# A change to a kernel

A Trainium2 kernel in raw Bass. Each change is traced through the code before it is run; then its result is given, and at the end why.

## The inputs

From the reference program:

~~~python
kernel_name = 'mk_adaln_d1_jaxref_r8_2581e8'
~~~

The reference program's inputs, by name, type and shape:

~~~text
L0_attn_x: float32 [16, 512, 128]
L0_attn_Wq: float32 [128, 128]
L0_attn_bq: float32 [128]
L0_attn_Wk: float32 [128, 128]
L0_attn_bk: float32 [128]
L0_attn_Wv: float32 [128, 128]
L0_attn_bv: float32 [128]
L0_attn_Wo: float32 [128, 128]
L0_attn_bo: float32 [128]
L0_attn_ln_g: float32 [128]
L0_attn_ln_b: float32 [128]
L0_ffn_router_w: float32 [128, 8]
L0_ffn_w_in: float32 [8, 128, 128]
L0_ffn_b_in: float32 [8, 128]
L0_ffn_w_out: float32 [8, 128, 128]
L0_ffn_b_out: float32 [8, 128]
L0_c: float32 [16, 128]
L0_wmod: float32 [128, 768]
~~~

## The kernel

This version passes the check below. Parts that the changes do not touch are left out, as marked.

~~~python
from contextlib import ExitStack
import concourse.bass as bass
from concourse import mybir
F32 = mybir.dt.float32
F32R = mybir.dt.float32r
ALU = mybir.AluOpType
ACT = mybir.ActivationFunctionType
AX = mybir.AxisListType
P = 128
LN_EPS = 1e-5
GATE_MIN = 0.25
HEAD_DIM = 8
DMA = 16
def adaln_block(nc, x, Wq, bq, Wk, bk, Wv, bv, Wo, bo, ln_g, ln_b, router_w, w_in, b_in, w_out, b_out, c, wmod, out, gate_scratch, route_scratch):
    NB, NTOK, C = x.shape
    T = NTOK // P
    NE = router_w.shape[1]
    HEADS = C // HEAD_DIM
    NMOD = wmod.shape[1] // C
    ROW = 32
    U = 4
    ON_POOL = (1, 3)
    PARTS = 4
# ... lines 24 to 26 left out
    with ExitStack() as ctx:
        def sb(name, shape, dt=F32):
            return ctx.enter_context(nc.sbuf_tensor(name, shape, dt))
        def sem(name):
            return ctx.enter_context(nc.semaphore(name))
        ident = sb("ident", [P, P])
        ones_col = sb("ones_col", [P, 1])
        neg_half = sb("neg_half", [P, T])
        blockmask = sb("blockmask", [P, P])
        w_nat = sb("w_nat", [P, 4, P])
        wqv_hi = sb("wqv_hi", [P, 2, P], F32R)
        wqv_lo = sb("wqv_lo", [P, 2, P], F32R)
        wk_hi = sb("wk_hi", [P, P], F32R)
        wk_lo = sb("wk_lo", [P, P], F32R)
        woT = sb("woT", [P, P])
        wo_gain = sb("wo_gain", [P, P])
        NROW = NE + 3
        rows = sb("rows", [NROW, P])
        cols = sb("cols", [P, NROW])
        bo_bc = sb("bo_bc", [NB, P])
        bv_mask = sb("bv_mask", [P, P])
        bq_ld = sb("bq_ld", [33, P])
        bq_tmp = sb("bq_tmp", [33, P], F32R)
        bq_pad = sb("bq_pad", [P, P], F32R)
        bq_ones = sb("bq_ones", [P, P], F32R)
        bq_ones32 = sb("bq_ones32", [P, P])
        rw = sb("rw", [P, NE])
        win = sb("win", [P, NE, P])
        win_hi = sb("win_hi", [P, NE, P], F32R)
        win_lo = sb("win_lo", [P, NE, P], F32R)
        wout = sb("wout", [P, NE, P])
        bout_ld = sb("bout_ld", [2 * NE, P])
        bout_hi = sb("bout_hi", [P, P], F32R)
        bout_lo = sb("bout_lo", [P, P], F32R)
        c_sb = sb("c_sb", [NB, P])
        silu_c = sb("silu_c", [NB, P])
        silu_cT = sb("silu_cT", [P, NB])
        wmod_sb = sb("wmod_sb", [P, NMOD, P])
        modT = sb("modT", [P, NB, 5])
        gsign_b = sb("gsign_b", [P, NB])
        gabs_b = sb("gabs_b", [P, NB])
        gsign_a = sb("gsign_a", [NB, P])
        gabs_a = sb("gabs_a", [NB, P])
        ga_rows = sb("ga_rows", [NB, 2, P])
        lnb_bc = sb("lnb_bc", [P, NB])
        attn_const = sb("attn_const", [NB, P])
# ... lines 73 to 120 left out
        top2 = sb("top2", [P, T, 8])
# ... lines 122 to 129 left out
        gate2 = sb("gate2", [P, T, P])
# ... lines 131 to 136 left out
        pH = ctx.enter_context(nc.psum_tensor("pH", [P, 2, NTOK], F32))
        pC = ctx.enter_context(nc.psum_tensor("pC", [P, NTOK], F32))
        pY = ctx.enter_context(nc.psum_tensor("pY", [P, NTOK], F32))
        pB = ctx.enter_context(nc.psum_tensor("pB", [P, NTOK], F32))
        pQV = ctx.enter_context(nc.psum_tensor("pQV", [P, T, 2, P], F32))
        pA = ctx.enter_context(nc.psum_tensor("pA", [P, NTOK], F32))
        pQV_flat = pQV[:, :, :, :].rearrange("p t w c -> p (t w c)")
        pQT = pQV_flat[:, 0:NTOK]
        pS = pC[:, 0:P]
        pSSQ = pB[:, T * NE:T * NE + T]
        q_view = pQV[:, :, 0, :].rearrange("p t (h d) -> p t h d", d=HEAD_DIM)
        s = {n: sem(n) for n in (
            "x_loaded loads_a loads_b const_set const_ready silu_ready tr_w tr_small cols_ready w_hi_ready prep_w mm_mod prep_mod "
            "mm_const rows_ready gates_stored gates_loaded prep_v prep_b prep_c  "
            "st1_done mv1_done ve1_done rstd1_ready xn1_ready "
            "hT_done modA_ready h_ready hhi_ready hlo_ready kT_done kmax_done kbmax_done kshift_ready ek_exp kinv_ready qv_done qmax_done qs_ready v_ready "
            "eq_ready qsum_done qinv_ready qn_ready ekT_done ek_ready qT_done qT_ready state_done s1_done s2_done smean_done s_ready out_done "
# ... lines 154 to 157 left out
        ).split() + [f"part{j}_{half}" for j in range(PARTS) for half in range(2)]}
        def w(eng, name, value):
            if not (isinstance(value, int) and value <= 0):
                eng.wait_ge(s[name], value)
        def weighed(b, e):
            if e < 0:
                b, e = b - 1, e + NE
            mine = [i for i in range(NE) if (i in ON_POOL) == (e in ON_POOL)]
            return "vp_done" if e in ON_POOL else "v_done", len(mine) * b + mine.index(e) + 1
        LOADS_A = 12
        LOADS_B = 7
        N_FULL = NB - 4
        def run(eng, step):
            for b in (-4, -3, -2, -1, 0):
                step(b, b % 2)
            with eng.Fori(1, N_FULL - 2, 2) as i:
                step(i, 1)
                step(i + 1, 0)
            for b in range(N_FULL - 1, NB + 1):
                step(b, b % 2)
        def has(b, stage):
            return not isinstance(b, int) or 0 <= b + stage < NB
        block = ctx.enter_context(nc.Block())
        @block.sync
        def _(sp):
            sp.dma_start(x_all[:, 0, :, :], x_v[0]).then_inc(s["x_loaded"], DMA)
            def spread_mod_gates():
                sp.wait_ge(s["rows_ready"], 3)
                sp.dma_start(gate_scratch, ga_rows[:, :, :].rearrange("b w c -> b (w c)")).then_inc(s["gates_stored"], DMA)
                sp.wait_ge(s["gates_stored"], DMA)
                sp.dma_start(gates[:, :, :, :].rearrange("p b w c -> p (b w c)"),
                             gate_scratch.rearrange("(a b) n -> a (b n)", a=1).to_broadcast([P, NB * 2 * P])).then_inc(s["gates_loaded"], DMA)
            def step(b, par):
                nxt = (par + 1) % 2
                if has(b, 5):
                    sp.wait_ge(s["x_loaded"], DMA * (b + 5))
                    sp.dma_start(x_all[:, b + 5, :, :], x_v[b + 5]).then_inc(s["x_loaded"], DMA)
                if isinstance(b, int) and b == -3:
                    spread_mod_gates()
                if has(b, -1):
                    sp.wait_ge(s["out_ready"], b)
                    sp.dma_start(out_v[b - 1], x_all[:, b - 1, :, :]).then_inc(s["stored"], DMA)
                if has(b, 1):
                    sp.wait_ge(s["gf_ready"], b + 2)
                    sp.dma_start(route_scratch[nxt], gate_rows[ROW:ROW + NE, :]).then_inc(s["row_stored"], DMA)
                    sp.wait_ge(s["row_stored"], DMA * (b + 2))
                    for j in range(PARTS):
                        es = slice(j * NE // PARTS, (j + 1) * NE // PARTS)
                        sp.dma_start(gate_bc[:, nxt, es, :].rearrange("p e n -> p (e n)"),
                                     route_scratch[nxt, es, :].rearrange("(a e) n -> a (e n)", a=1).to_broadcast([P, NE // PARTS * NTOK])
                                     ).then_inc(s[f"part{j}_{nxt}"], DMA)
            run(sp, step)
            sp.wait_ge(s["stored"], DMA * NB)
        @block.gpsimd
        def _(pool):
            pool.memset(ident[:, :], 0.0).then_inc(s["const_set"], 1)
            pool.memset(blockmask[:, :], 1.0).then_inc(s["const_set"], 1)
            pool.memset(neg_half[:, :], -0.5)
            pool.memset(ones_col[:, :], 1.0)
            pool.memset(gate2[:, :, :], 0.0)
            pool.memset(top2[:, :, :], 3.0e38).then_inc(s["const_set"], 1)
            pool.wait_ge(s["const_set"], 1)
            pool.affine_select(out=ident[:, :], in_=ident[:, :], compare_op=ALU.not_equal, fill=1.0, base=0,
                               pattern=[[-1, P]], channel_multiplier=1).then_inc(s["const_ready"], 1)
            pool.wait_ge(s["const_set"], 2)
            bm = blockmask[:, :].rearrange("p (h d) -> p h d", d=HEAD_DIM)
            pool.affine_select(out=bm, in_=bm, compare_op=ALU.is_ge, fill=0.0, base=0,
                               pattern=[[-HEAD_DIM, HEADS], [0, HEAD_DIM]], channel_multiplier=1).then_inc(s["const_set"], 1)
            pool.wait_ge(s["const_set"], 4)
            pool.affine_select(out=bm, in_=bm, compare_op=ALU.is_ge, fill=0.0, base=HEAD_DIM - 1,
                               pattern=[[HEAD_DIM, HEADS], [0, HEAD_DIM]], channel_multiplier=-1).then_inc(s["const_ready"], 1)
            def rstd_L(n):
                pool.wait_ge(s["ve1_done"], n + 1)
                pool.tensor_tensor(rstd1[:, :], ve1[:, :], neg_half[:, :], ALU.pow).then_inc(s["rstd1_ready"], 1)
            def mod_A(n):
                pool.tensor_copy(modA[:, :], modT[:, n, 0:2]).then_inc(s["modA_ready"], 1)
            def mod_B(n, par):
                w(pool, "h2hi_ready", n - 1)
                pool.tensor_copy(modB[:, par, :], modT[:, n, 2:4]).then_inc(s["modB_ready"], 1)
            def mod_G(b, par):
                w(pool, "yg_ready", b - 1)
                pool.tensor_copy(modG[:, par, :], modT[:, b, 4:5]).then_inc(s["modG_ready"], 1)
            def gated_const(n):
                pool.tensor_tensor(x_all[:, n, :, :], x_all[:, n, :, :],
                                   gates[:, n, 1, :].unsqueeze(1).to_broadcast([P, T, P]), ALU.add).then_inc(s["xg_ready"], 1)
                pool.tensor_tensor(wog[:, :], wo_gain[:, :], gates[:, n, 0, :], ALU.mult).then_inc(s["wog_ready"], 1)
            def rstd_O(n):
                pool.wait_ge(s["veo_done"], n + 1)
                pool.tensor_tensor(rstd_o[:, :], ve_o[:, :], neg_half[:, :], ALU.pow).then_inc(s["rstdo_ready"], 1)
            def h2_low(n, par):
                pool.wait_ge(s["h2hi_ready"], n + 1)
                pool.tensor_tensor(h2_lo[:, par, :], h2[:, :], h2_hi[:, par, :].bitcast(F32), ALU.subtract).then_inc(s["h2lo_ready"], 1)
            def weigh(b, par, e):
                pool.wait_ge(s["gelu_done"], NE * b + e + 1)
                pool.wait_ge(s[f"part{e * PARTS // NE}_{par}"], DMA // 2 * (b + 2 - par))
                w(pool, "mm2_done", NE * b + e - U + 1)
                pool.tensor_tensor(v[:, e % U, :], u[:, e % U, :], gate_bc[:, par, e, :], ALU.mult).then_inc(s["vp_done"], 1)
            def rstd_B(n):
                pool.wait_ge(s["ve2_done"], n + 1)
                pool.tensor_tensor(rstd2[:, :], ve2[:, :], neg_half[:, :], ALU.pow).then_inc(s["rstd2_ready"], 1)
            def step(b, par):
                Y, M, B, A2, A1, L = (has(b, k) for k in range(-1, 5))
                nxt = (par + 1) % 2
                if isinstance(b, int) and b == -3:
                    pool.wait_ge(s["prep_mod"], 5)
                if isinstance(b, int) and b == -2:
                    pool.wait_ge(s["gates_loaded"], DMA)
                    pool.wait_ge(s["prep_c"], 1)
                if B:
                    mod_B(b + 1, nxt)
                if M:
                    mod_G(b, par)
                if A1:
                    mod_A(b + 3)
                if L:
                    rstd_L(b + 4)
                if A2:
                    gated_const(b + 2)
                if M:
                    weigh(b, par, 1)
                if B:
                    h2_low(b + 1, nxt)
                if M:
                    weigh(b, par, 3)
                if A2:
                    rstd_O(b + 2)
                    rstd_B(b + 2)
            run(pool, step)
        @block.scalar
        def _(act):
            la, lb = s["loads_a"], s["loads_b"]
            act.dma_start(c_sb[:, :], c).then_inc(la, DMA)
            act.dma_start(wmod_sb[:, :, :], wmod.rearrange("k (j c) -> k j c", j=NMOD)).then_inc(la, DMA)
            for j, wt in enumerate((Wq, Wv, Wk, Wo)):
                act.dma_start(w_nat[:, j, :], wt).then_inc(la, DMA)
            act.dma_start(rows[0:NE, :], b_in).then_inc(la, DMA)
            for j, r in enumerate((bk, ln_g, ln_b)):
                act.dma_start(rows[NE + j:NE + j + 1, :], r.rearrange("(a n) -> a n", a=1)).then_inc(la, DMA)
            act.dma_start(bo_bc[:, :], bo.rearrange("(a n) -> a n", a=1).to_broadcast([NB, P])).then_inc(la, DMA)
            act.dma_start(bv_mask[:, :], bv.rearrange("(a n) -> a n", a=1).to_broadcast([P, P])).then_inc(la, DMA)
            act.dma_start(bq_ld[0:1, :], bq.rearrange("(a n) -> a n", a=1)).then_inc(lb, DMA)
            act.dma_start(bq_ld[32:33, :], bq.rearrange("(a n) -> a n", a=1)).then_inc(lb, DMA)
            act.dma_start(rw[:, :], router_w).then_inc(lb, DMA)
            act.dma_start(win[:, :, :], w_in.rearrange("e d h -> d e h")).then_inc(lb, DMA)
            act.dma_start(wout[:, :, :], w_out.rearrange("e h d -> h e d")).then_inc(lb, DMA)
            act.dma_start(bout_ld[0:NE, :], b_out).then_inc(lb, DMA)
            act.dma_start(bout_ld[NE:2 * NE, :], b_out).then_inc(lb, DMA)
            act.wait_ge(la, DMA * LOADS_A)
            act.activation(silu_c[:, :], c_sb[:, :], ACT.Silu).then_inc(s["silu_ready"], 1)
            act.wait_ge(s["tr_w"], 4)
            act.activation(wqv_hi[:, :, :].rearrange("p a c -> p (a c)"), pQT[:, 0:2 * P], ACT.Copy).then_inc(s["w_hi_ready"], 1)
            act.activation(wk_hi[:, :], pQT[:, 2 * P:3 * P], ACT.Copy).then_inc(s["w_hi_ready"], 1)
            act.activation(woT[:, :], pQT[:, 3 * P:4 * P], ACT.Copy).then_inc(s["w_hi_ready"], 1)
            act.wait_ge(lb, DMA * LOADS_B)
            act.activation(win_hi[:, :, :], win[:, :, :], ACT.Copy).then_inc(s["w_hi_ready"], 1)
            def h_evac(n):
                act.wait_ge(s["hT_done"], n + 1)
                act.wait_ge(s["modA_ready"], n + 1)
                act.activation(h[:, :], pA[:, :], ACT.Identity, bias=modA[:, 1:2], scale=modA[:, 0:1]).then_inc(s["h_ready"], 1)
                act.activation(h_hi[:, :], pA[:, :], ACT.Identity, bias=modA[:, 1:2], scale=modA[:, 0:1]).then_inc(s["hhi_ready"], 1)
            def h2_evac(n, par):
                act.wait_ge(s["h2T_done"], n + 1)
                act.wait_ge(s["modB_ready"], n + 1)
                w(act, "h2lo_ready", n)
                act.activation(h2[:, :], pB[:, :], ACT.Identity, bias=modB[:, par, 1:2], scale=modB[:, par, 0:1]).then_inc(s["h2_ready"], 1)
                act.activation(h2_hi[:, par, :], pB[:, :], ACT.Identity, bias=modB[:, par, 1:2], scale=modB[:, par, 0:1]).then_inc(s["h2hi_ready"], 1)
            def exp_k(n):
                act.wait_ge(s["kshift_ready"], n + 1)
                act.activation(ekT[:, :], pA[:, :], ACT.Exp, bias=kshift[:, 0:1], accum_out=ksum[:, :]).then_inc(s["ek_exp"], 1)
            def exp_q(n):
                act.wait_ge(s["qs_ready"], n + 1)
# ... lines 329 to 332 left out
            def ek_evac(n):
                act.wait_ge(s["ekT_done"], n + 1)
                act.activation(ek[:, :, :].rearrange("p t c -> p (t c)"), pA[:, :], ACT.Copy).then_inc(s["ek_ready"], 1)
            def qT_evac(n):
                act.wait_ge(s["qT_done"], n + 1)
                act.activation(qT[:, :], pQT, ACT.Copy).then_inc(s["qT_ready"], 1)
            def v_evac(n):
                act.wait_ge(s["qs_ready"], n + 1)
                act.activation(v_sb[:, :, :], pQV[:, :, 1, :], ACT.Copy).then_inc(s["v_ready"], 1)
            def outT_evac(n):
                act.wait_ge(s["out_done"], n + 1)
                act.activation(sq[:, :], pC[:, :], ACT.Square).then_inc(s["sq_ready"], 1)
                act.activation(outT[:, :], pC[:, :], ACT.Copy).then_inc(s["outT_ready"], 1)
            def gateT_evac(n, par):
                act.wait_ge(s["gateT_done"], n + 1)
                w(act, "row_stored", DMA * n)
                act.activation(gate_rows[ROW:ROW + NE, :], pB[ROW:ROW + NE, :], ACT.Copy).then_inc(s["gf_ready"], 1)
                act.activation(gateT[:, par, :], pB[:, :], ACT.Copy).then_inc(s["gateT_ready"], 1)
            def gelu(b, e):
                act.wait_ge(s["mm1_done"], NE * b + e + 1)
                w(act, *weighed(b, e - U))
                act.activation(u[:, e % U, :], pH[:, e % 2, :], ACT.Gelu_apprx_tanh, bias=cols[:, e:e + 1]).then_inc(s["gelu_done"], 1)
            def y_gate(b, par):
                act.wait_ge(s["mm2_done"], NE * (b + 1))
                act.wait_ge(s["modG_ready"], b + 1)
                act.activation(yg[:, :], pY[:, :], ACT.Copy, scale=modG[:, par, 0:1]).then_inc(s["yg_ready"], 1)
            def step(b, par):
                Y, M, B, A2, A1, L = (has(b, k) for k in range(-1, 5))
                nxt = (par + 1) % 2
                if M:
                    gelu(b, 0)
                if A1:
                    h_evac(b + 3)
                if B:
                    h2_evac(b + 1, nxt)
                if M:
                    gelu(b, 1)
                if Y:
                    y_gate(b - 1, nxt)
                if M:
                    gelu(b, 2)
                if A2:
                    outT_evac(b + 2)
                if M:
                    gelu(b, 3)
                if B:
                    exp_router(b + 1)
                if A1:
                    exp_k(b + 3)
                    exp_q(b + 3)
                    v_evac(b + 3)
                if M:
                    gelu(b, 4)
                    gelu(b, 5)
                if B:
                    gateT_evac(b + 1, nxt)
                if A1:
                    ek_evac(b + 3)
                if M:
                    gelu(b, 6)
                    gelu(b, 7)
                if A1:
                    qT_evac(b + 3)
            run(act, step)
        @block.tensor
        def _(pe):
            mm = pe.matmul
            pe.wait_ge(s["const_ready"], 1)
            pe.wait_ge(s["loads_a"], DMA * LOADS_A)
            for j in range(4):
                pe.transpose(pQT[:, j * P:(j + 1) * P], w_nat[:, j, :], ident[:, :]).then_inc(s["tr_w"], 1)
            pe.transpose(pA[:, 0:NROW], rows[:, :], ident[0:NROW, 0:NROW]).then_inc(s["tr_small"], 1)
            pe.wait_ge(s["silu_ready"], 1)
            pe.transpose(pH[:, 0, 0:NB], silu_c[:, :], ident[0:NB, 0:NB]).then_inc(s["tr_small"], 1)
            pe.wait_ge(s["cols_ready"], 3)
            for i, j in enumerate((1, 0, 4, 3, 5)):
                mm(pB[:, i * NB:(i + 1) * NB], wmod_sb[:, j, :], silu_cT[:, :], start=True, stop=True)
            mm(pY[0:NB, 0:P], silu_cT[:, :], wmod_sb[:, 2, :], start=True, stop=True)
            pe.wait_ge(s["w_hi_ready"], 3)
            mm(pY[0:NB, P:2 * P], lnb_bc[:, :], woT[:, :], start=True, stop=True).then_inc(s["mm_mod"], 1)
            pe.wait_ge(s["prep_w"], 7)
            def hT(n):
                pe.wait_ge(s["xn1_ready"], T * (n + 1))
                w(pe, "ek_ready", n)
# ... lines 417 to 419 left out
            def kT(n):
                pe.wait_ge(s["hlo_ready"], n + 1)
                mm(pA[:, :], wk_hi[:, :], h_hi[:, :], start=True, stop=False)
                mm(pA[:, :], wk_lo[:, :], h_hi[:, :], start=False, stop=False)
                mm(pA[:, :], wk_hi[:, :], h_lo[:, :], start=False, stop=True).then_inc(s["kT_done"], 1)
            def qv(n):
                w(pe, "qT_ready", n)
# ... lines 427 to 515 left out
            def step(b, par):
                Y, M, B, A2, A1, L = (has(b, k) for k in range(-1, 5))
                nxt = (par + 1) % 2
                if M:
                    hidden(b, par, 0)
                if Y:
                    combine(b - 1, nxt, 6)
                if A1:
                    hT(b + 3)
                if B:
                    h2T(b + 1)
                if M:
                    hidden(b, par, 1)
                if Y:
                    combine(b - 1, nxt, 7)
                if A2:
                    state(b + 2)
                if M:
                    hidden(b, par, 2)
                if B:
                    logits(b + 1)
                if A1:
                    kT(b + 3)
                if M:
                    combine(b, par, 0)
                if A2:
                    attend(b + 2)
                if M:
                    hidden(b, par, 3)
                if A1:
                    qv(b + 3)
                if M:
                    combine(b, par, 1)
                    hidden(b, par, 4)
                if A2:
                    ssq(b + 2)
                    project(b + 2)
                if M:
                    combine(b, par, 2)
                if Y:
                    y_turn(b - 1)
                if M:
                    hidden(b, par, 5)
                    combine(b, par, 3)
                if A1:
                    ek_back(b + 3)
                if B:
                    gate_turn(b + 1)
                if M:
                    hidden(b, par, 6)
                    combine(b, par, 4)
                    hidden(b, par, 7)
                if A1:
                    q_turn(b + 3)
                if M:
                    combine(b, par, 5)
            run(pe, step)
        @block.vector
        def _(dve):
            dve.memset(bq_pad[:, :].bitcast(F32), 0.0)
            dve.memset(bq_ones32[:, :], 0.0)
            dve.memset(bout_hi[:, :].bitcast(F32), 0.0)
            dve.memset(bout_lo[:, :].bitcast(F32), 0.0).then_inc(s["prep_v"], 1)
            dve.wait_ge(s["prep_v"], 1)
            dve.memset(bq_ones32[0:1, :], 1.0)
            dve.memset(bq_ones32[32:33, :], 1.0).then_inc(s["prep_v"], 1)
            dve.wait_ge(s["prep_v"], 2)
            dve.tensor_copy(bq_ones[:, :], bq_ones32[:, :]).then_inc(s["prep_w"], 1)
            dve.wait_ge(s["tr_small"], 1)
            dve.tensor_copy(cols[:, :], pA[:, 0:NROW]).then_inc(s["cols_ready"], 1)
            dve.wait_ge(s["cols_ready"], 1)
            dve.tensor_copy(lnb_bc[:, :], cols[:, NE + 2:NE + 3].to_broadcast([P, NB])).then_inc(s["cols_ready"], 1)
            dve.wait_ge(s["tr_small"], 2)
            dve.tensor_copy(silu_cT[:, :], pH[:, 0, 0:NB]).then_inc(s["cols_ready"], 1)
            dve.wait_ge(s["w_hi_ready"], 3)
            dve.tensor_tensor(wqv_lo[:, :, :].rearrange("p a c -> p (a c)"), pQT[:, 0:2 * P],
                              wqv_hi[:, :, :].rearrange("p a c -> p (a c)").bitcast(F32), ALU.subtract).then_inc(s["prep_w"], 1)
            dve.tensor_tensor(wk_lo[:, :], pQT[:, 2 * P:3 * P], wk_hi[:, :].bitcast(F32), ALU.subtract).then_inc(s["prep_w"], 1)
            dve.tensor_scalar(wo_gain[:, :], woT[:, :], cols[:, NE + 1:NE + 2], None, ALU.mult).then_inc(s["prep_c"], 1)
            dve.wait_ge(s["mm_mod"], 1)
            pmod = pB[:, 0:5 * NB].rearrange("p (i b) -> p i b", b=NB)
            for i, plus in enumerate((1.0, 0.0, 1.0, 0.0)):
                dve.tensor_scalar(modT[:, :, i], pmod[:, i, :], plus, None, ALU.add).then_inc(s["prep_mod"], 1)
            def hold_gate(sign, mag, src, dst, done):
                dve.tensor_scalar(sign, src, 0.0, 2.0, ALU.is_ge, ALU.mult)
                dve.tensor_copy(mag, src).then_inc(s["prep_v"], 1)
                hold_gate.count += 1
                dve.wait_ge(s["prep_v"], hold_gate.count)
                dve.scalar_tensor_tensor(out=mag, in0=mag, scalar=-1.0, in1=src, op0=ALU.mult, op1=ALU.max).then_inc(s["prep_v"], 1)
                hold_gate.count += 1
                dve.wait_ge(s["prep_v"], hold_gate.count)
                dve.tensor_scalar(mag, mag, GATE_MIN, None, ALU.max).then_inc(s["prep_v"], 1)
                hold_gate.count += 1
                dve.wait_ge(s["prep_v"], hold_gate.count)
                dve.scalar_tensor_tensor(out=dst, in0=sign, scalar=-1.0, in1=mag, op0=ALU.add, op1=ALU.mult).then_inc(s[done], 1)
            hold_gate.count = 2
            hold_gate(gsign_b[:, :], gabs_b[:, :], pmod[:, 4, :], modT[:, :, 4], "prep_mod")
            hold_gate(gsign_a[:, :], gabs_a[:, :], pY[0:NB, 0:P], ga_rows[:, 0, :], "rows_ready")
            dve.tensor_tensor(attn_const[:, :], pY[0:NB, P:2 * P], bo_bc[:, :], ALU.add).then_inc(s["rows_ready"], 1)
            dve.wait_ge(s["rows_ready"], 2)
            dve.tensor_tensor(ga_rows[:, 1, :], ga_rows[:, 0, :], attn_const[:, :], ALU.mult).then_inc(s["rows_ready"], 1)
            dve.wait_ge(s["const_ready"], 2)
            dve.wait_ge(s["loads_a"], DMA * LOADS_A)
            dve.tensor_tensor(bv_mask[:, :], bv_mask[:, :], blockmask[:, :], ALU.mult).then_inc(s["prep_b"], 1)
            dve.wait_ge(s["loads_b"], DMA * LOADS_B)
            dve.tensor_copy(bq_pad[0:1, :], bq_ld[0:1, :]).then_inc(s["prep_w"], 1)
            dve.tensor_copy(bq_tmp[32:33, :], bq_ld[32:33, :])
            dve.tensor_copy(bout_hi[0:2 * NE, :], bout_ld[:, :]).then_inc(s["prep_v"], 1)
            dve.wait_ge(s["prep_v"], hold_gate.count + 1)
            dve.tensor_tensor(bq_pad[32:33, :], bq_ld[32:33, :], bq_tmp[32:33, :].bitcast(F32), ALU.subtract).then_inc(s["prep_w"], 1)
            dve.tensor_tensor(bout_lo[0:2 * NE, :], bout_ld[:, :], bout_hi[0:2 * NE, :].bitcast(F32), ALU.subtract).then_inc(s["prep_w"], 1)
            dve.wait_ge(s["w_hi_ready"], 4)
            dve.tensor_tensor(win_lo[:, :, :], win[:, :, :], win_hi[:, :, :].bitcast(F32), ALU.subtract).then_inc(s["prep_w"], 1)
            dve.wait_ge(s["prep_b"], 1)
            def x_here(n):
                dve.wait_ge(s["x_loaded"], DMA * (n + 1))
            def ln1_stats(n):
                for t in range(T):
                    dve.bn_stats(st1[:, t, :], x_all[:, n, t, :]).then_inc(s["st1_done"], 1)
            def ln1_stats_here(n):
                dve.wait_ge(s["st1_done"], T * n + T)
            def ln1_var(n):
                for t in range(T):
                    dve.bn_aggr(mv1[:, t, :], st1[:, t, :]).then_inc(s["mv1_done"], 1)
                dve.wait_ge(s["mv1_done"], T * n + T)
                dve.tensor_scalar(ve1[:, :], mv1[:, :, 1], LN_EPS, None, ALU.add).then_inc(s["ve1_done"], 1)
            def ln1_apply(n):
                dve.wait_ge(s["rstd1_ready"], n + 1)
                w(dve, "hT_done", n)
                for t in range(T):
                    dve.tensor_scalar(xn1[:, t, :], x_all[:, n, t, :], mv1[:, t, 0:1], rstd1[:, t:t + 1],
                                      ALU.subtract, ALU.mult).then_inc(s["xn1_ready"], 1)
            def h_low(n):
                dve.wait_ge(s["hhi_ready"], n + 1)
                dve.tensor_tensor(h_lo[:, :], h[:, :], h_hi[:, :].bitcast(F32), ALU.subtract).then_inc(s["hlo_ready"], 1)
            def k_max(n):
                dve.wait_ge(s["kT_done"], n + 1)
                dve.tensor_reduce(kmax[:, :], pA[:, :], AX.X, ALU.max).then_inc(s["kmax_done"], 1)
                dve.wait_ge(s["kmax_done"], n + 1)
                dve.tensor_tensor(kbmax[:, :], kmax[:, :], cols[:, NE:NE + 1], ALU.add).then_inc(s["kbmax_done"], 1)
                dve.wait_ge(s["kbmax_done"], n + 1)
                dve.tensor_tensor(kshift[:, :], cols[:, NE:NE + 1], kbmax[:, :], ALU.subtract).then_inc(s["kshift_ready"], 1)
            def q_shift(n):
                dve.wait_ge(s["qv_done"], n + 1)
                dve.tensor_reduce(qmax[:, :].rearrange("p (t h) -> p t h", t=T), q_view, AX.X, ALU.max).then_inc(s["qmax_done"], 1)
                dve.wait_ge(s["qmax_done"], n + 1)
                dve.tensor_tensor(qs[:, :, :].rearrange("p (t h) d -> p t h d", t=T), q_view,
                                  qmax[:, :].rearrange("p (t h) -> p t h", t=T).unsqueeze(3).to_broadcast([P, T, HEADS, HEAD_DIM]),
                                  ALU.subtract).then_inc(s["qs_ready"], 1)
            def q_sum(n):
                dve.wait_ge(s["eq_ready"], n + 1)
                dve.tensor_reduce(qsum[:, :], eq[:, :, :], AX.X, ALU.add).then_inc(s["qsum_done"], 1)
                dve.wait_ge(s["qsum_done"], n + 1)
                dve.reciprocal(qinv[:, :], qsum[:, :]).then_inc(s["qinv_ready"], 1)
            def q_norm(n):
                dve.wait_ge(s["qinv_ready"], n + 1)
                dve.tensor_tensor(qn[:, :, :], eq[:, :, :], qinv[:, :].unsqueeze(2).to_broadcast([P, T * HEADS, HEAD_DIM]),
                                   ALU.mult).then_inc(s["qn_ready"], 1)
            def k_inv(n):
                dve.wait_ge(s["ek_exp"], n + 1)
# ... lines 676 to 758 left out
            def step(b, par):
                Y, M, B, A2, A1, L = (has(b, k) for k in range(-1, 5))
                nxt = (par + 1) % 2
                if L:
                    x_here(b + 4)
                if Y:
                    weigh(b - 1, nxt, 7)
                if L:
                    ln1_stats(b + 4)
                    ln1_stats_here(b + 4)
                if A1:
                    h_low(b + 3)
                if L:
                    ln1_var(b + 4)
                if M:
                    weigh(b, par, 0)
                if A2:
                    state_out(b + 2)
                if L:
                    ln1_apply(b + 4)
                if B:
                    route(b + 1)
                if A1:
                    k_max(b + 3)
                if M:
                    weigh(b, par, 2)
                if A1:
                    q_shift(b + 3)
                if A2:
                    out_var(b + 2)
                if B:
                    gates_out(b + 1)
                if A2:
                    residual1(b + 2)
                    x1_here(b + 2)
                if Y:
                    residual2(b - 1)
                if A1:
                    k_inv(b + 3)
                if M:
                    weigh(b, par, 4)
                if A2:
                    ln2_stats(b + 2)
                    ln2_stats_here(b + 2)
                if A1:
                    q_sum(b + 3)
                    q_norm(b + 3)
                if A2:
                    ln2_var(b + 2)
                if M:
                    weigh(b, par, 5)
                    weigh(b, par, 6)
                if A2:
                    ln2_apply(b + 2)
            run(dve, step)
_INS = ["L0_attn_x", "L0_attn_Wq", "L0_attn_bq", "L0_attn_Wk", "L0_attn_bk", "L0_attn_Wv", "L0_attn_bv", "L0_attn_Wo",
        "L0_attn_bo", "L0_attn_ln_g", "L0_attn_ln_b", "L0_ffn_router_w", "L0_ffn_w_in", "L0_ffn_b_in", "L0_ffn_w_out",
        "L0_ffn_b_out", "L0_c", "L0_wmod"]
def kernel(**inputs):
# ... lines 818 to 822 left out
    for name in _INS:
        a = np.ascontiguousarray(inputs[name])
        arrays[f"in_{name}"] = a
        args.append(nc.dram_tensor(f"in_{name}", a.shape, mybir.dt.from_np(a.dtype), kind="ExternalInput").ap())
    x_shape = arrays["in_L0_attn_x"].shape
    out = nc.dram_tensor("out", x_shape, F32, kind="ExternalOutput").ap()
    gate_scratch = nc.dram_tensor("gate_scratch", (x_shape[0], 2 * P), F32, kind="Internal").ap()
    route_scratch = nc.dram_tensor("route_scratch", (2, arrays["in_L0_ffn_router_w"].shape[1], 4 * P), F32, kind="Internal").ap()
# ... lines 831 to 834 left out
~~~

## The check

Each version is built for the chip and then run in the instruction-level simulator with its race detector on. The run must end, and the outputs must be finite and agree with the reference within bounds. A version can fail by a data race, a semaphore race, a deadlock, NaN or inf, wrong values, a read of memory that it has not written, or a refusal by the build. The simulator fills memory that was never written with NaN and refuses most reads of bytes that still belong to an earlier tile. The race detector takes semaphore waits and drains, with what follows from them, as order. Queue order serves between TensorE's matmuls and transposes, except in the row-tile case below; on another engine it does not order a compute instruction's write after an earlier compute instruction's read, whatever the distance. It also counts as data races, when nothing orders them, two engines on one PSUM bank and 32-partition quadrant, reads included; two matmuls from different row tiles of one tiling mode into one bank and quadrant; and two Pool instructions in which different Q7 cores both read or both write the same 16 partitions, the cores being counted from each operand's start partition. A wait on an engine's compute instruction covers its earlier compute instructions. Most reads of SBUF or PSUM bytes last written under another tensor's name are refused, padding included.

## Change 1, to the kernel above

~~~diff
--- before.py
+++ after.py
@@ -146,8 +146,9 @@
         pSSQ = pB[:, T * NE:T * NE + T]
         q_view = pQV[:, :, 0, :].rearrange("p t (h d) -> p t h d", d=HEAD_DIM)
         s = {n: sem(n) for n in (
-            "x_loaded loads_a loads_b const_set const_ready silu_ready tr_w tr_small cols_ready w_hi_ready prep_w mm_mod prep_mod "
-            "mm_const rows_ready gates_stored gates_loaded prep_v prep_b prep_c  "
+            "x_loaded c_loaded w_loaded rows_loaded bias_loaded experts_loaded const_set const_ready bq_set silu_ready tr_silu tr_w tr_rows siluT_ready cols_ready "
+            "w_hi_ready attn_w_ready wo_gain_ready bv_ready mm_mod mm_ga prep_mod gate_steps ga_ready gates_stored gates_loaded "
+            "win_hi_ready bout_hi_ready expert_w_ready "
             "st1_done mv1_done ve1_done rstd1_ready xn1_ready "
             "hT_done modA_ready h_ready hhi_ready hlo_ready kT_done kmax_done kbmax_done kshift_ready ek_exp kinv_ready qv_done qmax_done qs_ready v_ready "
             "eq_ready qsum_done qinv_ready qn_ready ekT_done ek_ready qT_done qT_ready state_done s1_done s2_done smean_done s_ready out_done "
@@ -164,12 +165,12 @@
                 b, e = b - 1, e + NE
             mine = [i for i in range(NE) if (i in ON_POOL) == (e in ON_POOL)]
             return "vp_done" if e in ON_POOL else "v_done", len(mine) * b + mine.index(e) + 1
-        LOADS_A = 12
-        LOADS_B = 7
         N_FULL = NB - 4
-        def run(eng, step):
+        def run(eng, step, after={}):
             for b in (-4, -3, -2, -1, 0):
                 step(b, b % 2)
+                if b in after:
+                    after[b]()
             with eng.Fori(1, N_FULL - 2, 2) as i:
                 step(i, 1)
                 step(i + 1, 0)
@@ -181,8 +182,10 @@
         @block.sync
         def _(sp):
             sp.dma_start(x_all[:, 0, :, :], x_v[0]).then_inc(s["x_loaded"], DMA)
+            for j, wt in enumerate((Wq, Wv, Wk, Wo)):
+                sp.dma_start(w_nat[:, j, :], wt).then_inc(s["w_loaded"], DMA)
             def spread_mod_gates():
-                sp.wait_ge(s["rows_ready"], 3)
+                sp.wait_ge(s["ga_ready"], 3)
                 sp.dma_start(gate_scratch, ga_rows[:, :, :].rearrange("b w c -> b (w c)")).then_inc(s["gates_stored"], DMA)
                 sp.wait_ge(s["gates_stored"], DMA)
                 sp.dma_start(gates[:, :, :, :].rearrange("p b w c -> p (b w c)"),
@@ -211,21 +214,22 @@
         @block.gpsimd
         def _(pool):
             pool.memset(ident[:, :], 0.0).then_inc(s["const_set"], 1)
-            pool.memset(blockmask[:, :], 1.0).then_inc(s["const_set"], 1)
             pool.memset(neg_half[:, :], -0.5)
             pool.memset(ones_col[:, :], 1.0)
-            pool.memset(gate2[:, :, :], 0.0)
-            pool.memset(top2[:, :, :], 3.0e38).then_inc(s["const_set"], 1)
             pool.wait_ge(s["const_set"], 1)
             pool.affine_select(out=ident[:, :], in_=ident[:, :], compare_op=ALU.not_equal, fill=1.0, base=0,
                                pattern=[[-1, P]], channel_multiplier=1).then_inc(s["const_ready"], 1)
-            pool.wait_ge(s["const_set"], 2)
-            bm = blockmask[:, :].rearrange("p (h d) -> p h d", d=HEAD_DIM)
-            pool.affine_select(out=bm, in_=bm, compare_op=ALU.is_ge, fill=0.0, base=0,
-                               pattern=[[-HEAD_DIM, HEADS], [0, HEAD_DIM]], channel_multiplier=1).then_inc(s["const_set"], 1)
-            pool.wait_ge(s["const_set"], 4)
-            pool.affine_select(out=bm, in_=bm, compare_op=ALU.is_ge, fill=0.0, base=HEAD_DIM - 1,
-                               pattern=[[HEAD_DIM, HEADS], [0, HEAD_DIM]], channel_multiplier=-1).then_inc(s["const_ready"], 1)
+            def masks():
+                pool.memset(blockmask[:, :], 1.0).then_inc(s["const_set"], 1)
+                pool.wait_ge(s["const_set"], 2)
+                bm = blockmask[:, :].rearrange("p (h d) -> p h d", d=HEAD_DIM)
+                pool.affine_select(out=bm, in_=bm, compare_op=ALU.is_ge, fill=0.0, base=0,
+                                   pattern=[[-HEAD_DIM, HEADS], [0, HEAD_DIM]], channel_multiplier=1).then_inc(s["const_set"], 1)
+                pool.wait_ge(s["const_set"], 3)
+                pool.affine_select(out=bm, in_=bm, compare_op=ALU.is_ge, fill=0.0, base=HEAD_DIM - 1,
+                                   pattern=[[HEAD_DIM, HEADS], [0, HEAD_DIM]], channel_multiplier=-1).then_inc(s["const_ready"], 1)
+                pool.memset(gate2[:, :, :], 0.0)
+                pool.memset(top2[:, :, :], 3.0e38).then_inc(s["const_ready"], 1)
             def rstd_L(n):
                 pool.wait_ge(s["ve1_done"], n + 1)
                 pool.tensor_tensor(rstd1[:, :], ve1[:, :], neg_half[:, :], ALU.pow).then_inc(s["rstd1_ready"], 1)
@@ -259,10 +263,12 @@
                 Y, M, B, A2, A1, L = (has(b, k) for k in range(-1, 5))
                 nxt = (par + 1) % 2
                 if isinstance(b, int) and b == -3:
-                    pool.wait_ge(s["prep_mod"], 5)
+                    pool.wait_ge(s["prep_mod"], 4)
                 if isinstance(b, int) and b == -2:
                     pool.wait_ge(s["gates_loaded"], DMA)
-                    pool.wait_ge(s["prep_c"], 1)
+                    pool.wait_ge(s["wo_gain_ready"], 1)
+                if isinstance(b, int) and b == 0:
+                    pool.wait_ge(s["prep_mod"], 5)
                 if B:
                     mod_B(b + 1, nxt)
                 if M:
@@ -282,34 +288,32 @@
                 if A2:
                     rstd_O(b + 2)
                     rstd_B(b + 2)
-            run(pool, step)
+            run(pool, step, after={-4: masks})
         @block.scalar
         def _(act):
-            la, lb = s["loads_a"], s["loads_b"]
-            act.dma_start(c_sb[:, :], c).then_inc(la, DMA)
-            act.dma_start(wmod_sb[:, :, :], wmod.rearrange("k (j c) -> k j c", j=NMOD)).then_inc(la, DMA)
-            for j, wt in enumerate((Wq, Wv, Wk, Wo)):
-                act.dma_start(w_nat[:, j, :], wt).then_inc(la, DMA)
-            act.dma_start(rows[0:NE, :], b_in).then_inc(la, DMA)
+            act.dma_start(c_sb[:, :], c).then_inc(s["c_loaded"], DMA)
+            act.dma_start(wmod_sb[:, :, :], wmod.rearrange("k (j c) -> k j c", j=NMOD)).then_inc(s["c_loaded"], DMA)
+            act.dma_start(rows[0:NE, :], b_in).then_inc(s["rows_loaded"], DMA)
             for j, r in enumerate((bk, ln_g, ln_b)):
-                act.dma_start(rows[NE + j:NE + j + 1, :], r.rearrange("(a n) -> a n", a=1)).then_inc(la, DMA)
-            act.dma_start(bo_bc[:, :], bo.rearrange("(a n) -> a n", a=1).to_broadcast([NB, P])).then_inc(la, DMA)
-            act.dma_start(bv_mask[:, :], bv.rearrange("(a n) -> a n", a=1).to_broadcast([P, P])).then_inc(la, DMA)
-            act.dma_start(bq_ld[0:1, :], bq.rearrange("(a n) -> a n", a=1)).then_inc(lb, DMA)
-            act.dma_start(bq_ld[32:33, :], bq.rearrange("(a n) -> a n", a=1)).then_inc(lb, DMA)
-            act.dma_start(rw[:, :], router_w).then_inc(lb, DMA)
-            act.dma_start(win[:, :, :], w_in.rearrange("e d h -> d e h")).then_inc(lb, DMA)
-            act.dma_start(wout[:, :, :], w_out.rearrange("e h d -> h e d")).then_inc(lb, DMA)
-            act.dma_start(bout_ld[0:NE, :], b_out).then_inc(lb, DMA)
-            act.dma_start(bout_ld[NE:2 * NE, :], b_out).then_inc(lb, DMA)
-            act.wait_ge(la, DMA * LOADS_A)
+                act.dma_start(rows[NE + j:NE + j + 1, :], r.rearrange("(a n) -> a n", a=1)).then_inc(s["rows_loaded"], DMA)
+            for row in (0, 32):
+                act.dma_start(bq_ld[row:row + 1, :], bq.rearrange("(a n) -> a n", a=1)).then_inc(s["bias_loaded"], DMA)
+            act.dma_start(bo_bc[:, :], bo.rearrange("(a n) -> a n", a=1).to_broadcast([NB, P])).then_inc(s["bias_loaded"], DMA)
+            act.dma_start(bv_mask[:, :], bv.rearrange("(a n) -> a n", a=1).to_broadcast([P, P])).then_inc(s["bias_loaded"], DMA)
+            act.dma_start(rw[:, :], router_w).then_inc(s["experts_loaded"], DMA)
+            act.dma_start(win[:, :, :], w_in.rearrange("e d h -> d e h")).then_inc(s["experts_loaded"], DMA)
+            act.dma_start(wout[:, :, :], w_out.rearrange("e h d -> h e d")).then_inc(s["experts_loaded"], DMA)
+            for row in (0, NE):
+                act.dma_start(bout_ld[row:row + NE, :], b_out).then_inc(s["experts_loaded"], DMA)
+            act.wait_ge(s["c_loaded"], DMA * 2)
             act.activation(silu_c[:, :], c_sb[:, :], ACT.Silu).then_inc(s["silu_ready"], 1)
             act.wait_ge(s["tr_w"], 4)
             act.activation(wqv_hi[:, :, :].rearrange("p a c -> p (a c)"), pQT[:, 0:2 * P], ACT.Copy).then_inc(s["w_hi_ready"], 1)
             act.activation(wk_hi[:, :], pQT[:, 2 * P:3 * P], ACT.Copy).then_inc(s["w_hi_ready"], 1)
             act.activation(woT[:, :], pQT[:, 3 * P:4 * P], ACT.Copy).then_inc(s["w_hi_ready"], 1)
-            act.wait_ge(lb, DMA * LOADS_B)
-            act.activation(win_hi[:, :, :], win[:, :, :], ACT.Copy).then_inc(s["w_hi_ready"], 1)
+            def expert_parts():
+                act.wait_ge(s["experts_loaded"], DMA * 5)
+                act.activation(win_hi[:, :, :], win[:, :, :], ACT.Copy).then_inc(s["win_hi_ready"], 1)
             def h_evac(n):
                 act.wait_ge(s["hT_done"], n + 1)
                 act.wait_ge(s["modA_ready"], n + 1)
@@ -393,24 +397,30 @@
                     gelu(b, 7)
                 if A1:
                     qT_evac(b + 3)
-            run(act, step)
+            run(act, step, after={-3: expert_parts})
         @block.tensor
         def _(pe):
             mm = pe.matmul
             pe.wait_ge(s["const_ready"], 1)
-            pe.wait_ge(s["loads_a"], DMA * LOADS_A)
+            pe.wait_ge(s["silu_ready"], 1)
+            pe.transpose(pH[:, 0, 0:NB], silu_c[:, :], ident[0:NB, 0:NB]).then_inc(s["tr_silu"], 1)
+            pe.wait_ge(s["w_loaded"], DMA * 4)
             for j in range(4):
                 pe.transpose(pQT[:, j * P:(j + 1) * P], w_nat[:, j, :], ident[:, :]).then_inc(s["tr_w"], 1)
-            pe.transpose(pA[:, 0:NROW], rows[:, :], ident[0:NROW, 0:NROW]).then_inc(s["tr_small"], 1)
-            pe.wait_ge(s["silu_ready"], 1)
-            pe.transpose(pH[:, 0, 0:NB], silu_c[:, :], ident[0:NB, 0:NB]).then_inc(s["tr_small"], 1)
-            pe.wait_ge(s["cols_ready"], 3)
+            pe.wait_ge(s["rows_loaded"], DMA * 4)
+            pe.transpose(pC[:, 0:NROW], rows[:, :], ident[0:NROW, 0:NROW]).then_inc(s["tr_rows"], 1)
+            pe.wait_ge(s["siluT_ready"], 1)
             for i, j in enumerate((1, 0, 4, 3, 5)):
-                mm(pB[:, i * NB:(i + 1) * NB], wmod_sb[:, j, :], silu_cT[:, :], start=True, stop=True)
+                m = mm(pB[:, i * NB:(i + 1) * NB], wmod_sb[:, j, :], silu_cT[:, :], start=True, stop=True)
+            m.then_inc(s["mm_mod"], 1)
             mm(pY[0:NB, 0:P], silu_cT[:, :], wmod_sb[:, 2, :], start=True, stop=True)
+            pe.wait_ge(s["cols_ready"], 2)
             pe.wait_ge(s["w_hi_ready"], 3)
-            mm(pY[0:NB, P:2 * P], lnb_bc[:, :], woT[:, :], start=True, stop=True).then_inc(s["mm_mod"], 1)
-            pe.wait_ge(s["prep_w"], 7)
+            mm(pY[0:NB, P:2 * P], lnb_bc[:, :], woT[:, :], start=True, stop=True).then_inc(s["mm_ga"], 1)
+            pe.wait_ge(s["attn_w_ready"], 5)
+            def experts_here():
+                pe.wait_ge(s["experts_loaded"], DMA * 5)
+                pe.wait_ge(s["expert_w_ready"], 2)
             def hT(n):
                 pe.wait_ge(s["xn1_ready"], T * (n + 1))
                 w(pe, "ek_ready", n)
@@ -569,64 +579,69 @@
                     q_turn(b + 3)
                 if M:
                     combine(b, par, 5)
-            run(pe, step)
+            run(pe, step, after={-2: experts_here})
         @block.vector
         def _(dve):
             dve.memset(bq_pad[:, :].bitcast(F32), 0.0)
-            dve.memset(bq_ones32[:, :], 0.0)
             dve.memset(bout_hi[:, :].bitcast(F32), 0.0)
-            dve.memset(bout_lo[:, :].bitcast(F32), 0.0).then_inc(s["prep_v"], 1)
-            dve.wait_ge(s["prep_v"], 1)
+            dve.memset(bout_lo[:, :].bitcast(F32), 0.0)
+            dve.memset(bq_ones32[:, :], 0.0).then_inc(s["bq_set"], 1)
+            dve.wait_ge(s["bq_set"], 1)
             dve.memset(bq_ones32[0:1, :], 1.0)
-            dve.memset(bq_ones32[32:33, :], 1.0).then_inc(s["prep_v"], 1)
-            dve.wait_ge(s["prep_v"], 2)
-            dve.tensor_copy(bq_ones[:, :], bq_ones32[:, :]).then_inc(s["prep_w"], 1)
-            dve.wait_ge(s["tr_small"], 1)
-            dve.tensor_copy(cols[:, :], pA[:, 0:NROW]).then_inc(s["cols_ready"], 1)
-            dve.wait_ge(s["cols_ready"], 1)
-            dve.tensor_copy(lnb_bc[:, :], cols[:, NE + 2:NE + 3].to_broadcast([P, NB])).then_inc(s["cols_ready"], 1)
-            dve.wait_ge(s["tr_small"], 2)
-            dve.tensor_copy(silu_cT[:, :], pH[:, 0, 0:NB]).then_inc(s["cols_ready"], 1)
-            dve.wait_ge(s["w_hi_ready"], 3)
-            dve.tensor_tensor(wqv_lo[:, :, :].rearrange("p a c -> p (a c)"), pQT[:, 0:2 * P],
-                              wqv_hi[:, :, :].rearrange("p a c -> p (a c)").bitcast(F32), ALU.subtract).then_inc(s["prep_w"], 1)
-            dve.tensor_tensor(wk_lo[:, :], pQT[:, 2 * P:3 * P], wk_hi[:, :].bitcast(F32), ALU.subtract).then_inc(s["prep_w"], 1)
-            dve.tensor_scalar(wo_gain[:, :], woT[:, :], cols[:, NE + 1:NE + 2], None, ALU.mult).then_inc(s["prep_c"], 1)
-            dve.wait_ge(s["mm_mod"], 1)
+            dve.memset(bq_ones32[32:33, :], 1.0).then_inc(s["bq_set"], 1)
+            dve.wait_ge(s["bq_set"], 2)
+            dve.tensor_copy(bq_ones[:, :], bq_ones32[:, :]).then_inc(s["attn_w_ready"], 1)
             pmod = pB[:, 0:5 * NB].rearrange("p (i b) -> p i b", b=NB)
-            for i, plus in enumerate((1.0, 0.0, 1.0, 0.0)):
-                dve.tensor_scalar(modT[:, :, i], pmod[:, i, :], plus, None, ALU.add).then_inc(s["prep_mod"], 1)
             def hold_gate(sign, mag, src, dst, done):
                 dve.tensor_scalar(sign, src, 0.0, 2.0, ALU.is_ge, ALU.mult)
-                dve.tensor_copy(mag, src).then_inc(s["prep_v"], 1)
+                dve.tensor_copy(mag, src).then_inc(s["gate_steps"], 1)
                 hold_gate.count += 1
-                dve.wait_ge(s["prep_v"], hold_gate.count)
-                dve.scalar_tensor_tensor(out=mag, in0=mag, scalar=-1.0, in1=src, op0=ALU.mult, op1=ALU.max).then_inc(s["prep_v"], 1)
+                dve.wait_ge(s["gate_steps"], hold_gate.count)
+                dve.scalar_tensor_tensor(out=mag, in0=mag, scalar=-1.0, in1=src, op0=ALU.mult, op1=ALU.max).then_inc(s["gate_steps"], 1)
                 hold_gate.count += 1
-                dve.wait_ge(s["prep_v"], hold_gate.count)
-                dve.tensor_scalar(mag, mag, GATE_MIN, None, ALU.max).then_inc(s["prep_v"], 1)
+                dve.wait_ge(s["gate_steps"], hold_gate.count)
+                dve.tensor_scalar(mag, mag, GATE_MIN, None, ALU.max).then_inc(s["gate_steps"], 1)
                 hold_gate.count += 1
-                dve.wait_ge(s["prep_v"], hold_gate.count)
+                dve.wait_ge(s["gate_steps"], hold_gate.count)
                 dve.scalar_tensor_tensor(out=dst, in0=sign, scalar=-1.0, in1=mag, op0=ALU.add, op1=ALU.mult).then_inc(s[done], 1)
-            hold_gate.count = 2
-            hold_gate(gsign_b[:, :], gabs_b[:, :], pmod[:, 4, :], modT[:, :, 4], "prep_mod")
-            hold_gate(gsign_a[:, :], gabs_a[:, :], pY[0:NB, 0:P], ga_rows[:, 0, :], "rows_ready")
-            dve.tensor_tensor(attn_const[:, :], pY[0:NB, P:2 * P], bo_bc[:, :], ALU.add).then_inc(s["rows_ready"], 1)
-            dve.wait_ge(s["rows_ready"], 2)
-            dve.tensor_tensor(ga_rows[:, 1, :], ga_rows[:, 0, :], attn_const[:, :], ALU.mult).then_inc(s["rows_ready"], 1)
-            dve.wait_ge(s["const_ready"], 2)
-            dve.wait_ge(s["loads_a"], DMA * LOADS_A)
-            dve.tensor_tensor(bv_mask[:, :], bv_mask[:, :], blockmask[:, :], ALU.mult).then_inc(s["prep_b"], 1)
-            dve.wait_ge(s["loads_b"], DMA * LOADS_B)
-            dve.tensor_copy(bq_pad[0:1, :], bq_ld[0:1, :]).then_inc(s["prep_w"], 1)
-            dve.tensor_copy(bq_tmp[32:33, :], bq_ld[32:33, :])
-            dve.tensor_copy(bout_hi[0:2 * NE, :], bout_ld[:, :]).then_inc(s["prep_v"], 1)
-            dve.wait_ge(s["prep_v"], hold_gate.count + 1)
-            dve.tensor_tensor(bq_pad[32:33, :], bq_ld[32:33, :], bq_tmp[32:33, :].bitcast(F32), ALU.subtract).then_inc(s["prep_w"], 1)
-            dve.tensor_tensor(bout_lo[0:2 * NE, :], bout_ld[:, :], bout_hi[0:2 * NE, :].bitcast(F32), ALU.subtract).then_inc(s["prep_w"], 1)
-            dve.wait_ge(s["w_hi_ready"], 4)
-            dve.tensor_tensor(win_lo[:, :, :], win[:, :, :], win_hi[:, :, :].bitcast(F32), ALU.subtract).then_inc(s["prep_w"], 1)
-            dve.wait_ge(s["prep_b"], 1)
+            hold_gate.count = 0
+            def attention_parts():
+                dve.wait_ge(s["tr_silu"], 1)
+                dve.tensor_copy(silu_cT[:, :], pH[:, 0, 0:NB]).then_inc(s["siluT_ready"], 1)
+                dve.wait_ge(s["tr_rows"], 1)
+                dve.tensor_copy(cols[:, :], pC[:, 0:NROW]).then_inc(s["cols_ready"], 1)
+                dve.wait_ge(s["cols_ready"], 1)
+                dve.tensor_copy(lnb_bc[:, :], cols[:, NE + 2:NE + 3].to_broadcast([P, NB])).then_inc(s["cols_ready"], 1)
+                dve.wait_ge(s["mm_mod"], 1)
+                for i, plus in enumerate((1.0, 0.0, 1.0, 0.0)):
+                    dve.tensor_scalar(modT[:, :, i], pmod[:, i, :], plus, None, ALU.add).then_inc(s["prep_mod"], 1)
+                dve.wait_ge(s["w_hi_ready"], 3)
+                dve.tensor_tensor(wqv_lo[:, :, :].rearrange("p a c -> p (a c)"), pQT[:, 0:2 * P],
+                                  wqv_hi[:, :, :].rearrange("p a c -> p (a c)").bitcast(F32), ALU.subtract).then_inc(s["attn_w_ready"], 1)
+                dve.tensor_tensor(wk_lo[:, :], pQT[:, 2 * P:3 * P], wk_hi[:, :].bitcast(F32), ALU.subtract).then_inc(s["attn_w_ready"], 1)
+                dve.wait_ge(s["bias_loaded"], DMA * 4)
+                dve.tensor_copy(bq_tmp[32:33, :], bq_ld[32:33, :]).then_inc(s["bq_set"], 1)
+                dve.tensor_copy(bq_pad[0:1, :], bq_ld[0:1, :]).then_inc(s["attn_w_ready"], 1)
+                dve.wait_ge(s["bq_set"], 3)
+                dve.tensor_tensor(bq_pad[32:33, :], bq_ld[32:33, :], bq_tmp[32:33, :].bitcast(F32), ALU.subtract).then_inc(s["attn_w_ready"], 1)
+                dve.tensor_scalar(wo_gain[:, :], woT[:, :], cols[:, NE + 1:NE + 2], None, ALU.mult).then_inc(s["wo_gain_ready"], 1)
+                dve.wait_ge(s["mm_ga"], 1)
+                hold_gate(gsign_a[:, :], gabs_a[:, :], pY[0:NB, 0:P], ga_rows[:, 0, :], "ga_ready")
+                dve.tensor_tensor(attn_const[:, :], pY[0:NB, P:2 * P], bo_bc[:, :], ALU.add).then_inc(s["ga_ready"], 1)
+                dve.wait_ge(s["ga_ready"], 2)
+                dve.tensor_tensor(ga_rows[:, 1, :], ga_rows[:, 0, :], attn_const[:, :], ALU.mult).then_inc(s["ga_ready"], 1)
+            def state_parts():
+                dve.wait_ge(s["const_ready"], 3)
+                dve.tensor_tensor(bv_mask[:, :], bv_mask[:, :], blockmask[:, :], ALU.mult).then_inc(s["bv_ready"], 1)
+                hold_gate(gsign_b[:, :], gabs_b[:, :], pmod[:, 4, :], modT[:, :, 4], "prep_mod")
+                dve.wait_ge(s["bv_ready"], 1)
+            def expert_parts():
+                dve.wait_ge(s["experts_loaded"], DMA * 5)
+                dve.tensor_copy(bout_hi[0:2 * NE, :], bout_ld[:, :]).then_inc(s["bout_hi_ready"], 1)
+                dve.wait_ge(s["win_hi_ready"], 1)
+                dve.tensor_tensor(win_lo[:, :, :], win[:, :, :], win_hi[:, :, :].bitcast(F32), ALU.subtract).then_inc(s["expert_w_ready"], 1)
+                dve.wait_ge(s["bout_hi_ready"], 1)
+                dve.tensor_tensor(bout_lo[0:2 * NE, :], bout_ld[:, :], bout_hi[0:2 * NE, :].bitcast(F32), ALU.subtract).then_inc(s["expert_w_ready"], 1)
             def x_here(n):
                 dve.wait_ge(s["x_loaded"], DMA * (n + 1))
             def ln1_stats(n):
@@ -810,7 +825,7 @@
                     weigh(b, par, 6)
                 if A2:
                     ln2_apply(b + 2)
-            run(dve, step)
+            run(dve, step, after={-4: attention_parts, -3: state_parts, -2: expert_parts})
 _INS = ["L0_attn_x", "L0_attn_Wq", "L0_attn_bq", "L0_attn_Wk", "L0_attn_bk", "L0_attn_Wv", "L0_attn_bv", "L0_attn_Wo",
         "L0_attn_bo", "L0_attn_ln_g", "L0_attn_ln_b", "L0_ffn_router_w", "L0_ffn_w_in", "L0_ffn_b_in", "L0_ffn_w_out",
         "L0_ffn_b_out", "L0_c", "L0_wmod"]
~~~

### Trace

1. The hunks, in order.
- Semaphore names: the `loads_*`, `prep_*`, `tr_small` and `rows_ready` names are replaced by finer ones.
- `run`: gains `after`, callbacks placed between the unrolled steps.
- sync: loads `w_nat` on `w_loaded`; gates wait on `ga_ready` 3.
- Pool: `blockmask`, `gate2` and `top2` setup moves to `masks()`, after step -4. `prep_mod` waits become 4 at step -3 and 5 at step 0.
- Scalar: loads split over five semaphores; `win_hi` made after step -3.
- TensorE: the silu transpose comes first, rows go to `pC` instead of `pA`, and `mm_mod` and `mm_ga` are separate. `experts_here` follows step -2.
- Vector: setup is cut into `attention_parts` (after -4), `state_parts` (after -3) and `expert_parts` (after -2).

2. Load counts. `w_loaded` gets 4 DMAs against `DMA * 4`. `c_loaded` gets 2 against 2. `rows_loaded` gets `b_in` plus three rows, 4 against 4. `bias_loaded` gets bq twice, bo and bv, 4 against 4. `experts_loaded` gets rw, win, wout and two bout halves, 5 against 5. Every wait asks for the full total, so no partial sum can satisfy it early. `wmod_sb` reaches TensorE through `pe.wait_ge(s["silu_ready"], 1)`, since Scalar waited `c_loaded` 32 before that increment.

3. Can the startup wait in a circle? Vector step -4 needs `x_loaded` 16 and `rstd1_ready` 1. Pool gives the latter after `ve1_done` 1, before `masks()`. TensorE does silu, weight and row transposes, then waits `siluT_ready`; Vector gives it after `tr_silu`. Vector then waits `tr_rows`, `mm_mod`, `w_hi_ready` 3, and delivers `attn_w_ready` as 1 (bq_ones), 2, 3 (low parts), 4, 5 (bq_pad rows) before it waits `mm_ga`. TensorE issues `mm_ga` before waiting `attn_w_ready` 5. No circle there.

4. Later callbacks. Vector `expert_parts` waits `win_hi_ready`, given by Scalar after its step -3, while Vector has finished -2. TensorE waits `expert_w_ready` 2 only after its own step -2. Pool step -2 needs `gates_loaded`, fed by `ga_ready` 3 from Vector after -4. None of these printed waits points forwards in stage.

5. PSUM setup banks. Is `pC` free when `state` first uses it? Vector reads it in `tensor_copy(cols[:, :], pC[:, 0:NROW])`, and TensorE passes `cols_ready` 2 before any step. `pH` is closed by `siluT_ready`. `pQV` is rewritten by `qv(0)` after `attn_w_ready` 5, which covers both low-part reads; Scalar finished its three copies before Vector began, by `w_hi_ready` 3. `pY` is read only after `mm_ga`, so no bank sharing arises.

6. `pB` now holds `pmod[:, 4, :]` until after Vector step -3. The first later TensorE writer is `ssq(0)` at step -2, whose body is left out. Its sources follow `attend(0)` and Vector's `state_out(0)`, also left out. Step -3 runs hT, kT, qv, ek_back and q_turn, and the printed ones write `pA` or `pQV`. Nothing printed shows a conflict.

7. `modT`. `mod_A(0)` reads columns 0:2 after `prep_mod` 4. The late gate writes column 4, which are other bytes. `mod_G(0)` runs in Pool step 0, behind `pool.wait_ge(s["prep_mod"], 5)`. `gate_steps` counts 1 to 3 for gate a and 4 to 6 for gate b, with `hold_gate.count = 0` at the start. Each wait has one meaning.

8. Vector in-place and cleared buffers. `memset(bout_hi)` and `memset(bout_lo)` now precede the `bq_ones32` memset that increments `bq_set`; waiting `bq_set` 1 covers them and `bq_pad`. `bq_tmp` is read after `bq_set` 3, `bout_hi` after `bout_hi_ready`, `bv_mask` after `bv_ready`. All Vector write-then-read pairs in the new setup have a wait.

9. Pool constants. `const_set` is now 1 for ident, 2 for blockmask, 3 for the first mask select. `const_ready` is 1, 2, 3, and Vector waits 3 before touching `blockmask`, with `top2` and `gate2` covered too. `ones_col` precedes the ident select, so `const_ready` 1 covers it for TensorE.

10. Who orders `neg_half` for its first reader? It is written by `pool.memset(neg_half[:, :], -0.5)`, with no increment. Next come `memset(ones_col)` and `pool.wait_ge(s["const_set"], 1)`, which covers only the earlier ident memset. The ident `affine_select` increments `const_ready`, which Pool never waits on. Then step -4 calls `rstd_L(0)`: `pool.wait_ge(s["ve1_done"], n + 1)` and `pool.tensor_tensor(rstd1[:, :], ve1[:, :], neg_half[:, :], ALU.pow)`.

11. Could `ve1_done` 1 carry the order? Vector before it waited `bq_set` 1 and 2, `x_loaded` 16, `st1_done` 4 and `mv1_done` 4. Sync had waited on nothing from Pool for the first x load. None of these comes from Pool, so no path leads from the memset to the read.

12. The old code had one. `pool.wait_ge(s["const_set"], 4)` stood before step -4, and its increments 2 to 4 all lie behind the `neg_half` memset. Those waits moved into `masks()`, after `rstd_L(0)`. From `rstd_L(1)` on, `const_set` 2 covers the memset again, so only the first trip is bare.

13. Does Pool queue order suffice? The Trainium skill's GPSIMD Engine Reference says consecutive Pool instructions are no barrier between Q7 cores, though each core serves its own partitions; here both operands start at partition 0, so the same cores write and read. Values should be right, with two instructions and a DMA's delay between. The check, however, names semaphore waits and drains as order and grants queue order to TensorE; it does not plainly say a Pool read after a distant Pool write is ordered. This stays open, leaning to a race report.

14. Weighing. Loads, counters and progress close on printed lines, and so do the PSUM banks, except `pB`, whose order rests partly on left-out bodies. The single unordered pair is the `neg_half` memset against the `rstd_L(0)` read; it is present on every schedule, since the wait that covered it moved behind the read. Wrong values are unlikely. The forecast is a data race report on `neg_half`, with real doubt whether the detector counts a same-core Pool read after write at that distance.

Verdict before the run: it fails with a data race (chance of passing: 45 in 100).

### Result

The version failed with a data race.

~~~text
RaceCondition: Single-core race (core 0)
READ(neg_half) without proper synchronization with prior op WRITE(neg_half) which is Pool instruction #6, but this READ is only synchronized with Pool instructions through #5.
Prior Instruction I-218 :  PL Memset out=[dt.float32@neg_half_set:[[4, 128], [1, 4]]] mode=Const constant=3204448256 
Current Instruction I-225 :  PL TensorTensor wait:S[ve1_done]>=1 out=[dt.float32@rstd1_set:[[4, 128], [1, 4]]] in=[dt.float32@ve1_set:[[4, 128], [1, 4]], dt.float32@neg_half_set:[[4, 128], [1, 4]]] op=AluOpType.pow  update:S[rstd1_ready]++1
~~~

## Trying a fix

Steps 10 to 12 found this fault. The `WRITE(neg_half)`, I-218, is Pool instruction #6; the `READ`, I-225 in `rstd_L(0)`, is synchronized only through #5, the `ident` memset. A repair must put the write under a wait or an explicit drain before that read: `const_set` 1 already serves if `neg_half` is set first.

~~~diff
--- before.py
+++ after.py
@@ -214,6 +214,6 @@
         @block.gpsimd
         def _(pool):
+            pool.memset(neg_half[:, :], -0.5)
             pool.memset(ident[:, :], 0.0).then_inc(s["const_set"], 1)
-            pool.memset(neg_half[:, :], -0.5)
             pool.memset(ones_col[:, :], 1.0)
             pool.wait_ge(s["const_set"], 1)
~~~

With `neg_half` set ahead of `ident`, the wait on `const_set` 1 covers both memsets before `rstd_L(0)`. No count changes, and `ones_col` stays ahead of `const_ready` 1. What may still be hidden lies later: the gate's strided write of `modT` column 4 beside Pool's reads of other columns, and the `pB` order that rests on left-out lines. Both look sound, so a pass is likely. Chance of passing: 86 in 100.

The patched version passed the check.

The run confirms that `const_set` 1 now carries `neg_half` to its first reader, and that no fault behind it shows in the simulator, the `modT` and `pB` risks of the forecast included; the patched version was not run on a chip. The patch cures the race by placement: it adds no wait or count and keeps all the deferred setup. It gives up only that the `ident` memset comes first. No other printed place needs mending.

## Why change 1 failed

The deciding rule comes from the message: a Pool read needs a wait that reaches the prior Pool write, or an explicit drain after that write, even with two Pool instructions between them. In the first kernel `pool.wait_ge(s["const_set"], 4)` stood before `run`, and increments 3 and 4 came after the `neg_half` memset.

On a chip (not run) harm is unlikely. The Trainium skill's GPSIMD Engine Reference puts the stale-read hazard where a different core wrote the partitions. Here all operands span 128 partitions from the same start, so each core reads its own write, after two more Pool instructions and the wait for the x load.

The trace in hindsight. The forecast was right. Steps 10 and 11 decided it. Step 12 is false in "its increments 2 to 4 all lie behind the `neg_half` memset". In the old code increment 2 belongs to the `blockmask` memset, which stands before `neg_half`; only 3 (`top2`) and 4 (the first mask select) lie behind it. Its conclusion survives, since the wait was for 4. Step 1 is too broad in saying that the `prep_*` names are replaced: `prep_mod` stays, as the same step's Pool line shows. Its Scalar line is also off: Scalar's own loads now use four semaphores, and the fifth, `w_loaded`, counts the loads that moved to sync. Step 13 left open whether a same-core Pool read after write is reported; the message settles that it is. Step 6 rested partly on left-out bodies, and the patched version, which leaves those lines alone, clears it in the simulator.

To carry over. When setup is deferred past a first trip, list the writes without an increment of their own that the moved waits used to cover. Check that a remaining wait on an increment made by a compute instruction of the writing engine at or after each write, a drain, or a chain of waits through other engines still orders each write before its first read.
